# A change to a kernel

A Trainium2 kernel in raw Bass. Each change is traced through the code before it is run; then its result is given, and at the end why.

## The inputs

The reference program's inputs, by name, type and shape:

~~~text
x: float32 [16, 128, 256]
ctx_512: float32 [16, 128, 128]
itok_BxS2xS_0_7: int32 [16, 128, 128]
L0_attn_Wq: float32 [256, 256]
L0_attn_bq: float32 [256]
L0_attn_Wk: float32 [256, 256]
L0_attn_bk: float32 [256]
L0_attn_Wv: float32 [256, 256]
L0_attn_bv: float32 [256]
L0_attn_Wo: float32 [256, 256]
L0_attn_bo: float32 [256]
L0_xattn_proj_in: float32 [8, 512, 256]
L0_xattn_proj_out: float32 [8, 256, 512]
L0_ffn_weight: float32 [256, 256]
~~~

## The kernel

This version passes the check below. Parts that the changes do not touch are left out, as marked.

~~~python
from contextlib import ExitStack
import concourse.bass as bass
from concourse import mybir
ALU = mybir.AluOpType
ACT = mybir.ActivationFunctionType
AX_X = mybir.AxisListType.X
F32 = mybir.dt.float32
BF16 = mybir.dt.bfloat16
F16 = mybir.dt.float16
I32 = mybir.dt.int32
P = 128
BATCH, SEQ, D = 16, 128, 256
HEADS = 16
DH = D // HEADS
TOPK = 32
EXPERTS, HIDDEN = 8, 512
CD = D // P
CH = HIDDEN // P
UB = 2
UT = UB * SEQ
UNITS = BATCH // UB
HG = P // DH
GROUPS = HEADS // HG
TILES = UB * GROUPS
QB = P // HG
BLOCKS = SEQ // QB
FREE_BLOCKS = TOPK // QB
HALF = BLOCKS // 2
VW = DH + 1
SCALE = DH ** -0.5
EPS = 1e-5
MASKED = -1e30
TAKEN = -3e38
ROUND = 1.5 * 2.0 ** 23
QPOS, QNEG = 7, 8
RING_STEPS = 2 * EXPERTS
STAGED = 2
EXPONENT = 1 << 23
def block_at(j):
    return QB * j * (j + 1) // 2
def prob_at(j):
    return 64 * j if j < HALF else 64 * HALF + P * (j - HALF)
S_COLS = block_at(BLOCKS)
P_COLS = prob_at(BLOCKS)
SEL_FROM = prob_at(FREE_BLOCKS)
ROUNDS = TOPK // 8
STAGES = 2 * ROUNDS - 1
SEL_GROUP = (BLOCKS - FREE_BLOCKS) // 2
SEL_STEPS = 2 * STAGES
def expert_steps():
    steps = [("L1", 0, 0), ("L1", 0, 1)]
    for e in range(1, EXPERTS):
        steps += [("L1", e, 0), ("L2", e - 1, 0), ("L1", e, 1), ("L2", e - 1, 1)]
    return steps + [("L2", EXPERTS - 1, 0), ("L2", EXPERTS - 1, 1)]
SLOTS = 4 * EXPERTS
LAG = 11
PREP_SLOTS = 6
def build_schedule(iteration):
    steps = expert_steps()
    at = [[] for _ in range(SLOTS + 4)]
    def put(slot, engine, name, off, *args):
        at[slot].append((engine, name, off, args))
    for s in range(SLOTS):
        kind, e, i = steps[(s - LAG) % SLOTS]
        put(s, "pe", kind, 1 if s >= LAG else 2, e, i)
        if kind == "L1":
            put(s, "act", "relu", 1 if s >= LAG else 2, e, i)
            put(s, "pool", "h_low", 1 if s >= LAG else 2, e, i)
        kind, e, i = steps[(s - LAG - 2) % SLOTS]
        if kind == "L2":
            put(s, "dve", "gated_sum", 1 if s >= LAG + 2 else 2, e, i)
    for k in range(TILES):
        b = 8 * k
        put(b, "dve", "first_max", 0, k)
        put(b + 1, "act", "exp", 0, k)
        for r in range(STAGES):
            put(b + 1 + r // 2, "dve", "select", 0, k, r)
        put(b + 5, "dve", "keep", 0, k)
        n, s = (k + 1 if k < TILES - 1 else 0), b + 4
        put(s, "pe", "scores", 0 if k < TILES - 1 else -1, n)
        put(s + 1, "act", "copy_scores", 0 if k < TILES - 1 else -1, n)
        off, b = (0, b + 8) if k < TILES - 1 else (1, 0)
        b -= 1 if off == 0 else 0
        for half in range(2):
            put(b + half, "pe", "turn_probs", off, k, half)
            put(b + half, "act", "copy_probs", off, k, half)
        put(b + 3, "pe", "attend", off, k)
        put(b + (5 if off == 0 else 4), "dve", "normalise", off, k)
    put(0, "sp", "load_ctx", 1)
    put(0, "sp", "load_x", 1)
    put(4, "pe", "v", 0)
    put(4, "act", "copy_v", 0)
    put(5, "sp", "load_xt", -1)
    put(3, "pool", "x_plus_bo", 1)
    put(5, "pe", "turn_o", 1)
    put(5, "act", "copy_ot", 1)
    put(6, "pe", "out_proj", 1)
    put(6, "dve", "ln1_stats", 1)
    put(6, "pool", "rstd", 1, 0)
    put(7, "dve", "ln1_apply", 1)
    put(8, "pe", "turn_x1", 1)
    put(8, "act", "x1t_high", 1)
    put(8, "dve", "x1t_low", 1)
    for b in range(UB):
        put(4 + b, "dve", "gate_sums", 1, b)
    put(15, "dve", "gate_scale", 1)
    put(13, "dve", "ln2_stats", 2)
    put(13, "pool", "rstd", 2, 1)
    put(15, "dve", "ln2_apply", 2)
    put(16, "pe", "turn_x2", 2)
    put(16, "act", "x2t_high", 2)
    put(16, "dve", "x2t_low", 2)
    put(17, "pe", "hadamard", 2)
    put(17, "dve", "quantise", 2)
    put(18, "act", "to_q4", 2)
    put(20, "pe", "turn_q4", 2)
    put(20, "act", "copy_q4t", 2)
    put(21, "pe", "ffn", 2)
    put(22, "dve", "ln3_stats", 2)
    put(22, "pool", "rstd", 2, 2)
    put(23, "dve", "ln3_apply", 2)
    put(23, "sp", "store", 2)
    put(19, "pe", "q", -1)
    put(19, "act", "copy_q", -1)
    put(22, "pe", "k", -1)
    put(22, "act", "copy_k", -1)
    for k in range(TILES):
        put(22 + k, "pool", "spread_q", -1, k)
    for e in range(EXPERTS):
        for engine, name, after in (("sp", "load_w", 0), ("act", "w_squares", 0), ("pe", "w_sum", 2),
                                    ("dve", "w_scale", 3), ("act", "w_high", 3), ("dve", "w1_low", 5),
                                    ("pool", "w2_low", 5)):
            it, slot = divmod(PREP_SLOTS * e + after, SLOTS)
            if it == iteration:
                put(slot, engine, name, it, e)
    if iteration == 0:
        put(4, "act", "ffn_abs", 0)
        put(5, "pe", "ffn_sum", 0)
        put(6, "dve", "ffn_ternary", 0)
    return [x for slot in at for x in slot]
SCHEDULE = build_schedule(None)
FIRST_SCHEDULES = {0: build_schedule(0), 1: build_schedule(1)}
FIRST_LOOP, LAST_LOOP = 2, UNITS - 2
ITERATIONS = UNITS + 2
def decoder_layer(nc, x, xt, ctx_w, itok, wqt, bq, wkt, bk, wvt, bv, wot, bo, w1t, w2t, ffnt,
                  c_ident, c_hadamard, c_causal, c_heads, out):
    with ExitStack() as stack:
        def sb(name, shape, dt=F32):
            return stack.enter_context(nc.sbuf_tensor(name, shape, dt))
        def sem(name):
            return stack.enter_context(nc.semaphore(name))
        def bank(name):
            return stack.enter_context(nc.psum_tensor(name, [P, 512], F32))
        wq_sb, wk_sb, wv_sb, wo_sb = (sb(n, [P, CD, D]) for n in ("wq_sb", "wk_sb", "wv_sb", "wo_sb"))
        bq_sb, bk_sb, bv_sb = (sb(n, [P, CD]) for n in ("bq_sb", "bk_sb", "bv_sb"))
        bo_sb = sb("bo_sb", [P, D])
        w1_hi, w1_lo = (sb(n, [P, EXPERTS, CD, HIDDEN], F16) for n in ("w1_hi", "w1_lo"))
        w2_hi, w2_lo = (sb(n, [P, EXPERTS, CH, D], F16) for n in ("w2_hi", "w2_lo"))
        w1_raw = sb("w1_raw", [P, STAGED, CD, HIDDEN])
        w2_raw = sb("w2_raw", [P, STAGED, CH, D])
        w_sq = sb("w_sq", [P, EXPERTS, 2])
        w_ms = sb("w_ms", [P, EXPERTS, 2])
        w_half = sb("w_half", [P, EXPERTS, 2], I32)
        w_pow = sb("w_pow", [P, EXPERTS, 2])
        w_inv = sb("w_inv", [P, EXPERTS, 2])
        w_undo = sb("w_undo", [P, EXPERTS])
        had_sb = sb("had_sb", [P, CD, D])
        had_h = sb("had_h", [P, CD, D], F16)
        ffn_sb = sb("ffn_sb", [P, CD, D])
# ... lines 170 to 180 left out
        kt_sb = sb("kt_sb", [P, GROUPS, UT])
        q_spread = sb("q_spread", [P, TILES, BLOCKS, HG, QB])
        v_sb = sb("v_sb", [P, UB * HEADS, VW])
        s_sb = sb("s_sb", [P, 2, S_COLS])
# ... lines 185 to 201 left out
        rstd = sb("rstd", [P, 3, UB])
# ... lines 203 to 211 left out
        gate = sb("gate", [P, UB, EXPERTS])
        h_raw = sb("h_raw", [P, 2, 2, UT])
        h_hi, h_lo = sb("h_hi", [P, 2, CH, UT], F16), sb("h_lo", [P, 2, CH, UT], F16)
        acc = sb("acc", [P, UB, D])
# ... lines 216 to 225 left out
        ps_z = [bank("ps_z0"), bank("ps_z1")]
        ps_o = [bank("ps_o0"), bank("ps_o1")]
        misc_h = ps_misc[:, :].bitcast(BF16)
        s_const, s_qk, s_vo, s_ffnw = sem("s_const"), sem("s_qk"), sem("s_vo"), sem("s_ffnw")
        w_loaded = [sem(f"w_loaded{i}") for i in range(STAGED)]
        w_squared, w_summed, w_step, w_high_ready, w_low_step, w2_low_ready, w_undo_step, had_cast = (
            sem(n) for n in ("w_squared", "w_summed", "w_step", "w_high_ready", "w_low_step", "w2_low_ready",
                             "w_undo_step", "had_cast"))
        s_xt, s_x, s_ctx, s_store = sem("xt_loaded"), sem("x_loaded"), sem("ctx_loaded"), sem("out_stored")
        zeroed, pool_const, cast_done, ffn_prep, ffn_abs, ffn_sum = (
            sem("zeroed"), sem("pool_const"), sem("cast_done"), sem("ffn_prep"), sem("ffn_abs"), sem("ffn_sum"))
        q_ready, k_ready, v_ready, s_ready, pt_ready, pv_ready = (
            sem(n) for n in ("q_ready", "k_ready", "v_ready", "s_ready", "pt_ready", "pv_ready"))
        ot_ready, y_ready, x1t_ready, l1_done, l2_done = (
            sem(n) for n in ("ot_ready", "y_ready", "x1t_ready", "l1_done", "l2_done"))
        x2t_ready, xh_ready, q4t_ready, f_ready = (
            sem(n) for n in ("x2t_ready", "xh_ready", "q4t_ready", "f_ready"))
        q_copied, k_copied, v_copied, s_copied, pt_copied, ot_copied = (
            sem(n) for n in ("q_copied", "k_copied", "v_copied", "s_copied", "pt_copied", "ot_copied"))
        x1t_high, x2t_high, q4t_copied, relu_done, e_ready, q4_ready = (
            sem(n) for n in ("x1t_high", "x2t_high", "q4t_copied", "relu_done", "e_ready", "q4_ready"))
        x1t_low, x2t_low, w1_low_ready = sem("x1t_low"), sem("x2t_low"), sem("w1_low_ready")
        max_ready, nmax_ready, sel_step, p_ready, rsum_ready, o_ready = (
            sem(n) for n in ("max_ready", "nmax_ready", "sel_step", "p_ready", "rsum_ready", "o_ready"))
        t1_ready, t3_ready, gate_summed, gate_ready, acc_done, x1_ready, x2_ready, out_ready = (
            sem(n) for n in ("t1_ready", "t3_ready", "gate_summed", "gate_ready", "acc_done", "x1_ready",
                             "x2_ready", "out_ready"))
        stat_step = [sem(f"stat_step{i}") for i in range(3)]
        dve_held, pool_held = sem("dve_held"), sem("pool_held")
        quant_step, inv_ready, f_scaled = sem("quant_step"), sem("inv_ready"), sem("f_scaled")
        spread_ready, xb_ready, h_low_done = sem("spread_ready"), sem("xb_ready"), sem("h_low_done")
        eps_added = [sem(f"eps_added{i}") for i in range(3)]
        rstd_ready = [sem(f"rstd_ready{i}") for i in range(3)]
        MISC = {
            "q": (q_copied, 1, lambda k: 1), "k": (k_copied, 1, lambda k: 1), "v": (v_copied, 1, lambda k: 1),
            "attend": (o_ready, TILES, lambda k: k + 1), "turn_o": (ot_copied, 1, lambda k: 1),
            "out_proj": (t1_ready, 1, lambda k: 1), "turn_x1": (x1t_low, 1, lambda k: 1),
            "turn_x2": (x2t_low, 1, lambda k: 1),
            "hadamard": (quant_step, 4, lambda k: 3), "turn_q4": (q4t_copied, 1, lambda k: 1),
            "ffn": (f_scaled, 1, lambda k: 1),
        }
        def walk(engine, step, eng):
            def iteration(u, inside):
                for e, name, off, args in (SCHEDULE if inside else FIRST_SCHEDULES.get(u, SCHEDULE)):
                    if e == engine and (inside or 0 <= u - off < UNITS):
                        step(name, u - off, off, *args)
            for u in range(-1, FIRST_LOOP):
                iteration(u, False)
            with eng.Fori(FIRST_LOOP, LAST_LOOP + 1) as u:
                iteration(u, True)
            for u in range(LAST_LOOP + 1, ITERATIONS):
                iteration(u, False)
        def wait(eng, s, value):
            if not isinstance(value, int) or value > 0:
                eng.wait_ge(s, value)
        block = stack.enter_context(nc.Block())
        @block.sync
        def _(sp):
            def rows(a):
                return a.rearrange("(c p) n -> p c n", p=P)
            def load_xt(v):
                wait(sp, v_ready, v)
                sp.dma_start(xt_sb[:, :, :], rows(xt)[:, :, bass.ds(v * UT, UT)]).then_inc(s_xt, 16)
            def step(name, v, off, *args):
                if name == "load_xt":
                    if not isinstance(v, int) or v > 0:
                        load_xt(v)
                elif name == "load_x":
                    wait(sp, xb_ready, v)
                    sp.dma_start(x_sb[:, :, :], x.rearrange("b s d -> s b d")[:, bass.ds(v * UB, UB), :])\
                        .then_inc(s_x, 16)
                elif name == "load_ctx":
                    wait(sp, gate_summed, UB * v)
                    sp.dma_start(ctx_sb[:, :, :], ctx_w.rearrange("b s k -> s b k")[:, bass.ds(v * UB, UB), :])\
                        .then_inc(s_ctx, 16)
                    sp.dma_start(itok_sb[:, :, :], itok.rearrange("b s k -> s b k")[:, bass.ds(v * UB, UB), :])\
                        .then_inc(s_ctx, 16)
                elif name == "load_w":
                    e, = args
                    wait(sp, w1_low_ready, e - STAGED + 1)
                    wait(sp, w2_low_ready, e - STAGED + 1)
                    sp.dma_start(w1_raw[:, e % STAGED, :, :], rows(w1t[e])).then_inc(w_loaded[e % STAGED], 16)
                    sp.dma_start(w2_raw[:, e % STAGED, :, :], rows(w2t[e])).then_inc(w_loaded[e % STAGED], 16)
                elif name == "store":
                    sp.wait_ge(out_ready, v + 1)
                    sp.dma_start(out.rearrange("b s d -> s b d")[:, bass.ds(v * UB, UB), :], out_sb[:, :, :])\
                        .then_inc(s_store, 16)
# ... lines 313 to 324 left out
            walk("sp", step, sp)
            sp.wait_ge(s_store, 16 * (UNITS + 1))
        CONSTS = 5 * 16
        @block.gpsimd
        def _(pool):
            nc.gpsimd.memset(minus_half[:, :], -0.5)
            nc.gpsimd.memset(ones[:, :], 1.0)
            nc.gpsimd.memset(v_sb[:, :, DH:VW], 1.0)
            nc.gpsimd.memset(pt_sb[:, :, :, :, :], 0.0).then_inc(pool_const, 1)
            pool.wait_ge(s_const, CONSTS)
            def step(name, v, off, *args):
                if name == "spread_q":
                    k, = args
                    b, g = divmod(k, GROUPS)
                    pool.wait_ge(q_copied, v + 1)
                    wait(pool, s_ready, 2 * (TILES * (v - 1) + k) + 2)
                    q_in = qt_sb[:, g, b * SEQ:(b + 1) * SEQ].rearrange("p (j a q) -> p j a q", a=1, q=QB)
                    nc.gpsimd.tensor_tensor(
                        q_spread[:, k, :, :, :], q_in.broadcast_to([P, BLOCKS, HG, QB]),
                        head_mask[:, :].rearrange("p (a h c) -> p a h c", a=1, c=1).broadcast_to([P, BLOCKS, HG, QB]),
                        ALU.mult).then_inc(spread_ready, 1)
                elif name == "x_plus_bo":
                    pool.wait_ge(s_x, 16 * (v + 1))
                    if isinstance(v, int) and v == 0:
                        pool.wait_ge(s_vo, 64)
                    wait(pool, t1_ready, v)
                    for b in range(UB):
                        last = nc.gpsimd.tensor_tensor(xb_sb[:, b, :], x_sb[:, b, :], bo_sb[:, :], ALU.add)
                    last.then_inc(xb_ready, 1)
                elif name == "h_low":
                    e, z = args
                    i = RING_STEPS * v + 2 * e + z
                    pool.wait_ge(relu_done, 2 * i + 2)
                    wait(pool, l2_done, RING_STEPS * v + 2 * e - 2)
                    nc.gpsimd.tensor_tensor(h_lo[:, e % 2, 2 * z:2 * z + 2, :], h_raw[:, z, :, :],
                                            h_hi[:, e % 2, 2 * z:2 * z + 2, :], ALU.subtract)\
                        .then_inc(h_low_done, 1)
                elif name == "w2_low":
                    e, = args
                    raw, hi = w2_raw[:, e % STAGED, :, :], w2_hi[:, e, :, :]
                    pool.wait_ge(w_high_ready, e + 1)
                    nc.gpsimd.tensor_scalar(raw, raw, w_pow[:, e, 1:2], 1.0, ALU.mult, ALU.mult)\
                        .then_inc(w_low_step, 1)
                    pool.wait_ge(w_low_step, e + 1)
                    nc.gpsimd.tensor_tensor(w2_lo[:, e, :, :], raw, hi, ALU.subtract).then_inc(w2_low_ready, 1)
                elif name == "rstd":
                    i, = args
                    pool.wait_ge(stat_step[i], 2 * (v + 1))
                    pool.sem_inc(pool_held, 1)
                    nc.gpsimd.tensor_scalar(var_eps[:, i, :], meanvar[:, i, :, 1], EPS, None, ALU.add)\
                        .then_inc(eps_added[i], 1)
                    pool.wait_ge(eps_added[i], v + 1)
                    nc.gpsimd.tensor_tensor(rstd[:, i, :], var_eps[:, i, :], minus_half[:, :], ALU.pow)\
                        .then_inc(rstd_ready[i], 1)
            walk("pool", step, pool)
        @block.scalar
        def _(act):
            act.wait_ge(s_const, CONSTS)
            act.activation(ident_h[:, :], ident[:, :], ACT.Copy)
            act.activation(causal_h[:, :], causal[:, :], ACT.Copy).then_inc(cast_done, 1)
            def step(name, v, off, *args):
                n = TILES * v + args[0] if name in ("exp", "copy_scores", "copy_probs") else None
                if name == "copy_q" or name == "copy_k":
# ... lines 388 to 390 left out
                    if name == "copy_q":
                        wait(act, spread_ready, TILES * v)
                    for g in range(GROUPS):
                        last = act.activation(dst[:, g, :], ps_misc[:, g * UT:(g + 1) * UT], ACT.Identity,
# ... lines 395 to 400 left out
                elif name == "copy_scores":
                    k, = args
                    wait(act, p_ready, n - 1)
                    act.wait_ge(s_ready, 2 * n + 1)
                    act.activation(s_sb[:, k % 2, block_at(HALF):S_COLS], ps_hi[:, 0:S_COLS - block_at(HALF)],
# ... lines 406 to 409 left out
                elif name == "exp":
                    k, = args
                    act.wait_ge(nmax_ready, n + 1)
                    wait(act, p_ready, n - 1)
                    wait(act, pt_ready, 2 * n - 2)
                    for j in range(BLOCKS):
                        m = QB * (j + 1)
# ... lines 417 to 421 left out
                elif name == "copy_probs":
                    k, half = args
                    rows = P if half else P // 2
                    act.wait_ge(pt_ready, 2 * n + half + 1)
                    wait(act, pv_ready, n - 1)
                    act.activation(
                        pt_sb[0:rows, k % 2, :, HALF * half:HALF * (half + 1), :].rearrange("p h j q -> p j h q"),
# ... lines 429 to 444 left out
                elif name == "relu":
                    e, z = args
                    i = RING_STEPS * v + 2 * e + z
                    act.wait_ge(l1_done, i + 1)
                    wait(act, l2_done, RING_STEPS * v + 2 * e - 2)
                    act.activation(h_hi[:, e % 2, 2 * z:2 * z + 2, :],
                                   ps_z[z][:, :].rearrange("p (c t) -> p c t", c=2), ACT.Relu)\
                        .then_inc(relu_done, 1)
                    wait(act, h_low_done, i - 1)
                    act.activation(h_raw[:, z, :, :],
                                   ps_z[z][:, :].rearrange("p (c t) -> p c t", c=2), ACT.Relu)\
# ... lines 456 to 467 left out
                elif name == "w_high":
                    e, = args
                    act.wait_ge(w_step, 3 * (e + 1))
                    act.activation(w1_hi[:, e, :, :], w1_raw[:, e % STAGED, :, :], ACT.Copy,
                                   scale=w_pow[:, e, 0:1])
# ... lines 473 to 483 left out
        def _(pe):
            misc_before = [None]
            def take_misc(name, v, off, k=0):
                if misc_before[0] is not None:
                    s, per_unit, count, v0, off0, k0 = misc_before[0]
                    if not isinstance(v, int) and isinstance(v0, int):
                        v0 = v + (off - off0 - 1)
                    elif isinstance(v, int) and not isinstance(v0, int):
                        v0 = LAST_LOOP - off0
                    pe.wait_ge(s, v0 * per_unit + count(k0))
                misc_before[0] = (*MISC[name], v, off, k)
            def project(w, ready):
                for g in range(GROUPS):
                    for c in range(CD):
                        last = pe.matmul(ps_misc[:, g * UT:(g + 1) * UT], w[:, c, g * P:(g + 1) * P],
                                         xt_sb[:, c, :], start=c == 0, stop=c == CD - 1)
                last.then_inc(ready, 1)
            def rows_by(lhs_parts, rhs, ready):
                terms = [(lhs, c) for c in range(CD) for lhs in lhs_parts]
                for b in range(UB):
                    for n, (lhs, c) in enumerate(terms):
                        last = pe.matmul(ps_misc[:, b * D:(b + 1) * D], lhs[:, c, b * SEQ:(b + 1) * SEQ],
                                         rhs[:, c, :], start=n == 0, stop=n == len(terms) - 1)
                last.then_inc(ready, 1)
            def turn(src, idn, ready, dst):
                for c in range(CD):
                    for b in range(UB):
                        last = pe.transpose(dst[:, c * UT + b * SEQ:c * UT + (b + 1) * SEQ],
                                            src[:, b, c * P:(c + 1) * P], idn[:, :])
                last.then_inc(ready, 1)
            def step(name, v, off, *args):
# ... lines 515 to 531 left out
                elif name == "scores":
# ... lines 533 to 539 left out
                    for half, ps in ((1, ps_hi), (0, ps_lo)):
                        wait(pe, s_copied, 2 * n - half)
                        base, end = block_at(HALF * half), block_at(HALF * (half + 1))
                        pe.matmul(ps[:, 0:end - base], ident_h[:, :], causal_h[:, base:end], start=True, stop=True,
# ... lines 544 to 551 left out
                elif name == "turn_probs":
                    k, half = args
                    n = TILES * v + k
                    pe.wait_ge(p_ready, n + 1)
                    wait(pe, pt_copied, 2 * n + half)
                    for i in range(HALF):
                        at = prob_at(HALF * half + i)
                        last = pe.transpose(ps_pt[:, i * P:(i + 1) * P], p_sb[:, k % 2, at:at + P], ident[:, :])
                    last.then_inc(pt_ready, 1)
                elif name == "attend":
                    k, = args
                    n = TILES * v + k
                    b, g = divmod(k, GROUPS)
                    pe.wait_ge(pt_copied, 2 * n + 2)
                    pe.wait_ge(v_copied, v + 1)
# ... lines 567 to 569 left out
                    last.then_inc(pv_ready, 1)
                elif name == "turn_o":
                    pe.wait_ge(o_ready, TILES * (v + 1))
                    turn(o_sb, ident, ot_ready, ps_misc)
                elif name == "out_proj":
                    pe.wait_ge(ot_copied, v + 1)
                    rows_by([ot_sb], wo_sb, y_ready)
                elif name == "turn_x1":
                    pe.wait_ge(x1_ready, v + 1)
                    turn(x1, ident, x1t_ready, ps_misc)
                elif name == "L1":
                    e, z = args
                    i = RING_STEPS * v + 2 * e + z
                    if e == 0 and z == 0:
                        pe.wait_ge(x1t_low, v + 1)
                    if off == 2 or isinstance(v, int):
                        pe.wait_ge(w1_low_ready, e + 1)
                    wait(pe, relu_done, 2 * i - 2)
                    for d in range(2):
                        at = (2 * z + d) * P
                        terms = [(w, x, c) for c in range(CD) for w, x in ((w1_lo, x1t_hi), (w1_hi, x1t_lo),
                                                                           (w1_hi, x1t_hi))]
                        for n, (w, x, c) in enumerate(terms):
                            last = pe.matmul(ps_z[z][:, d * UT:(d + 1) * UT], w[:, e, c, at:at + P], x[:, c, :],
                                             start=n == 0, stop=n == len(terms) - 1)
                    last.then_inc(l1_done, 1)
                elif name == "L2":
                    e, b = args
                    i = RING_STEPS * v + 2 * e + b
                    if off == 2 or isinstance(v, int):
                        pe.wait_ge(w2_low_ready, e + 1)
                    pe.wait_ge(h_low_done, RING_STEPS * v + 2 * e + 2)
                    wait(pe, acc_done, i - 1)
                    if isinstance(v, int) and v == 0 and e == 0:
                        pe.wait_ge(*((w_step, 3 * EXPERTS - 2), (ffn_prep, 1))[b])
                    terms = [(h, w, c) for c in range(CH) for h, w in ((h_lo, w2_hi), (h_hi, w2_lo), (h_hi, w2_hi))]
                    for n, (h, w, c) in enumerate(terms):
                        last = pe.matmul(ps_o[b][:, 0:D], h[:, e % 2, c, b * SEQ:(b + 1) * SEQ], w[:, e, c, :],
                                         start=n == 0, stop=n == len(terms) - 1)
                    last.then_inc(l2_done, 1)
                elif name == "w_sum":
                    e, = args
                    pe.wait_ge(w_squared, e + 1)
                    wait(pe, w_step, 3 * e - 2)
                    pe.matmul(ps_o[0][:, 0:2], ones[:, :], w_sq[:, e, :], start=True, stop=True)\
                        .then_inc(w_summed, 1)
                elif name == "turn_x2":
                    pe.wait_ge(x2_ready, v + 1)
                    turn(x2, ident, x2t_ready, ps_misc)
                elif name == "hadamard":
                    pe.wait_ge(x2t_low, v + 1)
                    pe.wait_ge(had_cast, 1)
                    rows_by([x2t_lo, x2t_hi], had_h, xh_ready)
                elif name == "turn_q4":
                    pe.wait_ge(q4_ready, v + 1)
                    turn(q4, ident_h, q4t_ready, misc_h)
                elif name == "ffn":
                    pe.wait_ge(q4t_copied, v + 1)
                    pe.wait_ge(ffn_prep, 3)
                    rows_by([q4t], tern_sb, f_ready)
            pe.wait_ge(s_qk, 32)
            walk("pe", step, pe)
        @block.vector
        def _(dve):
            V = nc.vector
            def layernorm_stats(i, src, v):
                for b in range(UB):
                    last = V.bn_stats(stats[:, i, b, :], src[:, b, :])
                last.then_inc(stat_step[i], 1)
                dve.wait_ge(stat_step[i], 2 * v + 1)
                dve.sem_inc(dve_held, 1)
                for b in range(UB):
                    last = V.bn_aggr(meanvar[:, i, b, :], stats[:, i, b, :])
                last.then_inc(stat_step[i], 1)
            def layernorm_apply(i, dst, src, v, ready):
                dve.wait_ge(rstd_ready[i], v + 1)
                for b in range(UB):
                    last = V.tensor_scalar(dst[:, b, :], src[:, b, :], meanvar[:, i, b, 0:1], rstd[:, i, b:b + 1],
                                           ALU.subtract, ALU.mult)
                last.then_inc(ready, 1)
            def step(name, v, off, *args):
                if name == "first_max":
                    k, = args
                    n = TILES * v + k
                    dve.wait_ge(s_copied, 2 * n + 2)
                    wait(dve, e_ready, n - 1)
                    dve.sem_inc(dve_held, 1)
                    for j in range(BLOCKS):
# ... lines 658 to 662 left out
                elif name == "select":
                    k, r = args
                    n = TILES * v + k
                    if r == 0:
                        wait(dve, p_ready, n)
                    for i, j in enumerate(range(FREE_BLOCKS, BLOCKS)):
                        m = QB * (j + 1)
# ... lines 670 to 683 left out
                elif name == "keep":
# ... lines 685 to 687 left out
                    dve.wait_ge(sel_step, SEL_STEPS * (n + 1))
                    wait(dve, pt_ready, 2 * n - 2)
                    V.scalar_tensor_tensor(p_sb[:, k % 2, SEL_FROM:P_COLS], taken[:, SEL_FROM:P_COLS], TAKEN,
                                           e_sb[:, k % 2, SEL_FROM:P_COLS], ALU.is_equal, ALU.mult)\
                        .then_inc(p_ready, 1)
                elif name == "normalise":
# ... lines 694 to 696 left out
                    dve.wait_ge(pv_ready, n + 1)
                    wait(dve, ot_ready, v)
                    pv = ps_misc[:, 0:HG * VW].rearrange("p (h c) -> p h c", c=VW)
                    V.reciprocal(rsum[:, :], pv[:, :, DH]).then_inc(rsum_ready, 1)
# ... lines 701 to 722 left out
                elif name == "gate_scale":
                    dve.wait_ge(gate_summed, UB * (v + 1))
                    dve.wait_ge(w_undo_step, 2)
                    wait(dve, acc_done, RING_STEPS * v)
                    undo = w_undo[:, :].rearrange("p (b e) -> p b e", b=1).broadcast_to([P, UB, EXPERTS])
                    V.tensor_tensor(gate[:, :, :], gate_raw[:, :, :], undo, ALU.mult).then_inc(gate_ready, 1)
                elif name in ("x1t_low", "x2t_low"):
                    high, hi, lo, done = ((x1t_high, x1t_hi, x1t_lo, x1t_low) if name == "x1t_low"
# ... lines 731 to 734 left out
                elif name == "ffn_ternary":
                    dve.wait_ge(ffn_sum, 1)
                    V.tensor_scalar(wscale[:, :], ps_o[1][:, 0:D], 1.0 / D, 1e-5, ALU.mult, ALU.max)\
                        .then_inc(ffn_prep, 1)
                    dve.wait_ge(ffn_prep, 1)
                    for c in range(CD):
                        V.scalar_tensor_tensor(tmp_a[:, c, :], wscale[:, :], 0.5, ffn_sb[:, c, :], ALU.mult,
                                               ALU.is_lt)
                        last = V.scalar_tensor_tensor(tmp_b[:, c, :], wscale[:, :], -0.5, ffn_sb[:, c, :], ALU.mult,
                                                      ALU.is_gt)
                    last.then_inc(ffn_prep, 1)
                    dve.wait_ge(ffn_prep, 2)
                    V.tensor_tensor(tern_sb[:, :, :], tmp_a[:, :, :], tmp_b[:, :, :], ALU.subtract)\
                        .then_inc(ffn_prep, 1)
                elif name == "w1_low":
                    e, = args
                    dve.wait_ge(w_high_ready, e + 1)
                    for c in range(CD):
                        last = V.scalar_tensor_tensor(w1_lo[:, e, c, :], w1_raw[:, e % STAGED, c, :],
                                                      w_pow[:, e, 0:1], w1_hi[:, e, c, :], ALU.mult, ALU.subtract)
                    last.then_inc(w1_low_ready, 1)
                elif name == "w_scale":
                    e, = args
                    dve.wait_ge(w_summed, e + 1)
                    V.tensor_scalar(w_ms[:, e, :], ps_o[0][:, 0:2], 1.0 / (HIDDEN * D), 1e-36, ALU.mult, ALU.max)\
                        .then_inc(w_step, 1)
                    dve.wait_ge(w_step, 3 * e + 1)
                    V.tensor_scalar(w_half[:, e, :], w_ms[:, e, :].bitcast(I32), 24, None, ALU.logical_shift_right)\
                        .then_inc(w_step, 1)
                    dve.wait_ge(w_step, 3 * e + 2)
                    V.tensor_scalar(w_pow[:, e, :].bitcast(I32), w_half[:, e, :], -float(EXPONENT),
                                    190.0 * EXPONENT, ALU.mult, ALU.add).then_inc(w_step, 1)
                    if e == EXPERTS - 1:
                        dve.wait_ge(w_step, 3 * EXPERTS)
                        V.tensor_scalar(w_inv[:, :, :].bitcast(I32), w_pow[:, :, :].bitcast(I32), -1.0,
                                        254.0 * EXPONENT, ALU.mult, ALU.add).then_inc(w_undo_step, 1)
                        dve.wait_ge(w_undo_step, 1)
                        V.tensor_tensor(w_undo[:, :], w_inv[:, :, 0], w_inv[:, :, 1], ALU.mult)\
                            .then_inc(w_undo_step, 1)
                elif name == "gated_sum":
                    e, b = args
                    i = RING_STEPS * v + 2 * e + b
                    dve.wait_ge(l2_done, i + 1)
                    if e == 0:
                        dve.wait_ge(gate_ready, v + 1)
                        wait(dve, x2_ready, v)
                    else:
                        dve.wait_ge(acc_done, i - 1)
                    prev = x1 if e == 0 else acc
                    V.scalar_tensor_tensor(acc[:, b, :], ps_o[b][:, 0:D], gate[:, b, e:e + 1], prev[:, b, :],
                                           ALU.mult, ALU.add).then_inc(acc_done, 1)
                elif name == "ln2_stats":
                    dve.wait_ge(acc_done, RING_STEPS * (v + 1))
                    layernorm_stats(1, acc, v)
                elif name == "ln2_apply":
                    layernorm_apply(1, x2, acc, v, x2_ready)
                elif name == "quantise":
                    dve.wait_ge(xh_ready, v + 1)
                    xh = ps_misc[:, :].rearrange("p (b n) -> p b n", b=UB)
                    V.tensor_reduce(amax[:, :], xh, AX_X, ALU.max, apply_absolute_value=True)\
                        .then_inc(quant_step, 1)
                    dve.wait_ge(quant_step, 4 * v + 1)
                    V.tensor_scalar(xscale[:, :], amax[:, :], 1e-5, 1.0 / QPOS, ALU.max, ALU.mult)\
                        .then_inc(quant_step, 1)
                    dve.wait_ge(quant_step, 4 * v + 2)
                    V.reciprocal(xscale_inv[:, :], xscale[:, :]).then_inc(inv_ready, 1)
                    dve.wait_ge(inv_ready, v + 1)
                    for b in range(UB):
                        last = V.tensor_scalar(rounded[:, b, :], xh[:, b, :], xscale_inv[:, b:b + 1], ROUND,
                                               ALU.mult, ALU.add)
                    last.then_inc(quant_step, 1)
                    dve.wait_ge(quant_step, 4 * v + 3)
                    V.tensor_scalar(clipped[:, :, :], rounded[:, :, :], ROUND - QNEG, ROUND + QPOS, ALU.max,
                                    ALU.min).then_inc(quant_step, 1)
                elif name == "ln3_stats":
                    dve.wait_ge(f_ready, v + 1)
                    for b in range(UB):
# ... lines 812 to 817 left out
                    layernorm_stats(2, t3, v)
                elif name == "ln3_apply":
                    dve.wait_ge(s_store, 16 * (v + 1))
                    layernorm_apply(2, out_sb, t3, v, out_ready)
# ... lines 822 to 826 left out
_INPUTS = ["x", "xt", "ctx_w", "itok", "wqt", "bq", "wkt", "bk", "wvt", "bv", "wot", "bo", "w1t", "w2t", "ffnt",
           "c_ident", "c_hadamard", "c_causal", "c_heads"]
def kernel(x, ctx_512, itok_BxS2xS_0_7, L0_attn_Wq, L0_attn_bq, L0_attn_Wk, L0_attn_bk, L0_attn_Wv, L0_attn_bv,
# ... lines 830 to 837 left out
    def by_chunk(bias):
        return np.asarray(bias).reshape(CD, P).T
# ... lines 840 to 856 left out
    args = [nc.dram_tensor(n, a.shape, mb.dt.from_np(a.dtype), kind="ExternalInput").ap() for n, a in arrays.items()]
    out = nc.dram_tensor("out", (BATCH, SEQ, D), mb.dt.float32, kind="ExternalOutput").ap()
# ... lines 859 to 862 left out
~~~

## The check

Each version is built for the chip and then run in the instruction-level simulator with its race detector on. The run must end, and the outputs must be finite and agree with the reference within bounds. A version can fail by a data race, a semaphore race, a deadlock, NaN or inf, wrong values, a read of memory that it has not written, or a refusal by the build. The simulator fills memory that was never written with NaN and refuses most reads of bytes that still belong to an earlier tile. The race detector takes semaphore waits and drains, with what follows from them, as order. Queue order serves between TensorE's matmuls and transposes, except in the row-tile case below; on another engine it does not order a compute instruction's write after an earlier compute instruction's read, whatever the distance. It also counts as data races, when nothing orders them, two engines on one PSUM bank and 32-partition quadrant, reads included; two matmuls from different row tiles of one tiling mode into one bank and quadrant; and two Pool instructions in which different Q7 cores both read or both write the same 16 partitions, the cores being counted from each operand's start partition. A wait on an engine's compute instruction covers its earlier compute instructions. Most reads of SBUF or PSUM bytes last written under another tensor's name are refused, padding included.

## Change 1, to the kernel above

~~~diff
--- before.py
+++ after.py
@@ -53,95 +53,118 @@
         steps += [("L1", e, 0), ("L2", e - 1, 0), ("L1", e, 1), ("L2", e - 1, 1)]
     return steps + [("L2", EXPERTS - 1, 0), ("L2", EXPERTS - 1, 1)]
 SLOTS = 4 * EXPERTS
-LAG = 11
+STEADY = {
+    "lag": 11,
+    "gated_sum": 2,
+    "exp": 1, "select": 1, "pace": 1, "keep": 5, "scores": 1, "scores_next_unit": 2, "copy_scores": 1, "turn_probs": 7, "attend": 10,
+    "normalise": 11,
+    "v": 4, "x_plus_bo": 3, "gate_sums": 4, "turn_o": 5, "out_proj": 6, "ln1_stats": 6, "ln1_apply": 7,
+    "turn_x1": 8, "gate_scale": 13,
+    "ln2_stats": 13, "ln2_apply": 15, "turn_x2": 16, "hadamard": 17, "quantise": 17, "to_q4": 18, "turn_q4": 20,
+    "ffn": 21, "ln3_stats": 22, "ln3_apply": 23,
+    "q": 19, "k": 22, "spread_q": 22,
+}
+DRAINING = STEADY | {}
+FILLING = STEADY | {"gate_scale": 15, "scores": 4, "scores_next_unit": 4, "attend": 10, "normalise": 12}
 PREP_SLOTS = 6
+PREP = {"load_w": 0, "w_squares": 0, "w_sum": 2, "w_scale": 3, "w_high": 3, "w1_low": 5, "w2_low": 5}
 def build_schedule(iteration):
+    slot = STEADY if iteration is None else FILLING if iteration < FIRST_LOOP else DRAINING
     steps = expert_steps()
-    at = [[] for _ in range(SLOTS + 4)]
-    def put(slot, engine, name, off, *args):
-        at[slot].append((engine, name, off, args))
+    placed = []
+    def put(s, engine, name, off, *args):
+        placed.append((s, (engine, name, off, args)))
+    lag = slot["lag"]
     for s in range(SLOTS):
-        kind, e, i = steps[(s - LAG) % SLOTS]
-        put(s, "pe", kind, 1 if s >= LAG else 2, e, i)
+        kind, e, i = steps[(s - lag) % SLOTS]
+        off = 1 if s >= lag else 2
+        put(s, "pe", kind, off, e, i)
         if kind == "L1":
-            put(s, "act", "relu", 1 if s >= LAG else 2, e, i)
-            put(s, "pool", "h_low", 1 if s >= LAG else 2, e, i)
-        kind, e, i = steps[(s - LAG - 2) % SLOTS]
+            put(s, "act", "relu", off, e, i)
+            put(s, "pool", "h_low", off, e, i)
+        s_sum = lag + slot["gated_sum"]
+        kind, e, i = steps[(s - s_sum) % SLOTS]
         if kind == "L2":
-            put(s, "dve", "gated_sum", 1 if s >= LAG + 2 else 2, e, i)
+            put(s, "dve", "gated_sum", 1 if s >= s_sum else 2, e, i)
     for k in range(TILES):
-        b = 8 * k
+        b = (SLOTS // TILES) * k
         put(b, "dve", "first_max", 0, k)
-        put(b + 1, "act", "exp", 0, k)
+        put(b + slot["exp"], "act", "exp", 0, k)
         for r in range(STAGES):
-            put(b + 1 + r // 2, "dve", "select", 0, k, r)
-        put(b + 5, "dve", "keep", 0, k)
-        n, s = (k + 1 if k < TILES - 1 else 0), b + 4
-        put(s, "pe", "scores", 0 if k < TILES - 1 else -1, n)
-        put(s + 1, "act", "copy_scores", 0 if k < TILES - 1 else -1, n)
-        off, b = (0, b + 8) if k < TILES - 1 else (1, 0)
-        b -= 1 if off == 0 else 0
-        for half in range(2):
-            put(b + half, "pe", "turn_probs", off, k, half)
-            put(b + half, "act", "copy_probs", off, k, half)
-        put(b + 3, "pe", "attend", off, k)
-        put(b + (5 if off == 0 else 4), "dve", "normalise", off, k)
+            put(b + slot["select"] + r // 2 * slot["pace"], "dve", "select", 0, k, r)
+        put(b + slot["keep"], "dve", "keep", 0, k)
+        if k < TILES - 1:
+            s, off, n = b + slot["scores"], 0, k + 1
+        else:
+            s, off, n = b + slot["scores_next_unit"], -1, 0
+        put(s, "pe", "scores", off, n)
+        put(s + slot["copy_scores"], "act", "copy_scores", off, n)
+        for name in ("turn_probs", "turn_probs2", "attend", "normalise"):
+            s = b + (slot["turn_probs"] + 1 if name == "turn_probs2" else slot[name])
+            off = 0
+            if k == TILES - 1:
+                s, off = max(s - SLOTS, 0), 1
+            if name[:4] == "turn":
+                half = int(name == "turn_probs2")
+                put(s, "pe", "turn_probs", off, k, half)
+                put(s, "act", "copy_probs", off, k, half)
+            else:
+                put(s, "pe" if name == "attend" else "dve", name, off, k)
     put(0, "sp", "load_ctx", 1)
     put(0, "sp", "load_x", 1)
-    put(4, "pe", "v", 0)
-    put(4, "act", "copy_v", 0)
-    put(5, "sp", "load_xt", -1)
-    put(3, "pool", "x_plus_bo", 1)
-    put(5, "pe", "turn_o", 1)
-    put(5, "act", "copy_ot", 1)
-    put(6, "pe", "out_proj", 1)
-    put(6, "dve", "ln1_stats", 1)
-    put(6, "pool", "rstd", 1, 0)
-    put(7, "dve", "ln1_apply", 1)
-    put(8, "pe", "turn_x1", 1)
-    put(8, "act", "x1t_high", 1)
-    put(8, "dve", "x1t_low", 1)
+    put(slot["v"], "pe", "v", 0)
+    put(slot["v"], "act", "copy_v", 0)
+    put(slot["v"] + 1, "sp", "load_xt", -1)
+    put(slot["x_plus_bo"], "pool", "x_plus_bo", 1)
     for b in range(UB):
-        put(4 + b, "dve", "gate_sums", 1, b)
-    put(15, "dve", "gate_scale", 1)
-    put(13, "dve", "ln2_stats", 2)
-    put(13, "pool", "rstd", 2, 1)
-    put(15, "dve", "ln2_apply", 2)
-    put(16, "pe", "turn_x2", 2)
-    put(16, "act", "x2t_high", 2)
-    put(16, "dve", "x2t_low", 2)
-    put(17, "pe", "hadamard", 2)
-    put(17, "dve", "quantise", 2)
-    put(18, "act", "to_q4", 2)
-    put(20, "pe", "turn_q4", 2)
-    put(20, "act", "copy_q4t", 2)
-    put(21, "pe", "ffn", 2)
-    put(22, "dve", "ln3_stats", 2)
-    put(22, "pool", "rstd", 2, 2)
-    put(23, "dve", "ln3_apply", 2)
-    put(23, "sp", "store", 2)
-    put(19, "pe", "q", -1)
-    put(19, "act", "copy_q", -1)
-    put(22, "pe", "k", -1)
-    put(22, "act", "copy_k", -1)
+        put(slot["gate_sums"] + b, "dve", "gate_sums", 1, b)
+    put(slot["turn_o"], "pe", "turn_o", 1)
+    put(slot["turn_o"], "act", "copy_ot", 1)
+    put(slot["out_proj"], "pe", "out_proj", 1)
+    put(slot["ln1_stats"], "dve", "ln1_stats", 1)
+    put(slot["ln1_stats"], "pool", "rstd", 1, 0)
+    put(slot["ln1_apply"], "dve", "ln1_apply", 1)
+    put(slot["turn_x1"], "pe", "turn_x1", 1)
+    put(slot["turn_x1"], "act", "x1t_high", 1)
+    put(slot["turn_x1"], "dve", "x1t_low", 1)
+    put(slot["gate_scale"], "dve", "gate_scale", 1)
+    put(slot["ln2_stats"], "dve", "ln2_stats", 2)
+    put(slot["ln2_stats"], "pool", "rstd", 2, 1)
+    put(slot["ln2_apply"], "dve", "ln2_apply", 2)
+    put(slot["turn_x2"], "pe", "turn_x2", 2)
+    put(slot["turn_x2"], "act", "x2t_high", 2)
+    put(slot["turn_x2"], "dve", "x2t_low", 2)
+    put(slot["hadamard"], "pe", "hadamard", 2)
+    put(slot["quantise"], "dve", "quantise", 2)
+    put(slot["to_q4"], "act", "to_q4", 2)
+    put(slot["turn_q4"], "pe", "turn_q4", 2)
+    put(slot["turn_q4"], "act", "copy_q4t", 2)
+    put(slot["ffn"], "pe", "ffn", 2)
+    put(slot["ln3_stats"], "dve", "ln3_stats", 2)
+    put(slot["ln3_stats"], "pool", "rstd", 2, 2)
+    put(slot["ln3_apply"], "dve", "ln3_apply", 2)
+    put(slot["ln3_apply"], "sp", "store", 2)
+    put(slot["q"], "pe", "q", -1)
+    put(slot["q"], "act", "copy_q", -1)
+    put(slot["k"], "pe", "k", -1)
+    put(slot["k"], "act", "copy_k", -1)
     for k in range(TILES):
-        put(22 + k, "pool", "spread_q", -1, k)
+        put(slot["spread_q"] + k, "pool", "spread_q", -1, k)
     for e in range(EXPERTS):
-        for engine, name, after in (("sp", "load_w", 0), ("act", "w_squares", 0), ("pe", "w_sum", 2),
-                                    ("dve", "w_scale", 3), ("act", "w_high", 3), ("dve", "w1_low", 5),
-                                    ("pool", "w2_low", 5)):
-            it, slot = divmod(PREP_SLOTS * e + after, SLOTS)
+        for engine, name in (("sp", "load_w"), ("act", "w_squares"), ("pe", "w_sum"), ("dve", "w_scale"),
+                             ("act", "w_high"), ("dve", "w1_low"), ("pool", "w2_low")):
+            it, s = divmod(PREP_SLOTS * e + PREP[name], SLOTS)
             if it == iteration:
-                put(slot, engine, name, it, e)
+                put(s, engine, name, it, e)
     if iteration == 0:
         put(4, "act", "ffn_abs", 0)
         put(5, "pe", "ffn_sum", 0)
         put(6, "dve", "ffn_ternary", 0)
-    return [x for slot in at for x in slot]
-SCHEDULE = build_schedule(None)
-FIRST_SCHEDULES = {0: build_schedule(0), 1: build_schedule(1)}
+    return [step for _, step in sorted(placed, key=lambda x: x[0])]
 FIRST_LOOP, LAST_LOOP = 2, UNITS - 2
 ITERATIONS = UNITS + 2
+SCHEDULE = build_schedule(None)
+SCHEDULES = {u: build_schedule(u) for u in (-1, 0, 1, UNITS, UNITS + 1)}
 def decoder_layer(nc, x, xt, ctx_w, itok, wqt, bq, wkt, bk, wvt, bv, wot, bo, w1t, w2t, ffnt,
                   c_ident, c_hadamard, c_causal, c_heads, out):
     with ExitStack() as stack:
@@ -266,7 +289,7 @@
         }
         def walk(engine, step, eng):
             def iteration(u, inside):
-                for e, name, off, args in (SCHEDULE if inside else FIRST_SCHEDULES.get(u, SCHEDULE)):
+                for e, name, off, args in (SCHEDULE if inside else SCHEDULES.get(u, SCHEDULE)):
                     if e == engine and (inside or 0 <= u - off < UNITS):
                         step(name, u - off, off, *args)
             for u in range(-1, FIRST_LOOP):
@@ -599,12 +622,13 @@
                     if off == 2 or isinstance(v, int):
                         pe.wait_ge(w2_low_ready, e + 1)
                     pe.wait_ge(h_low_done, RING_STEPS * v + 2 * e + 2)
-                    wait(pe, acc_done, i - 1)
+                    wait(pe, acc_done, i - 3)
                     if isinstance(v, int) and v == 0 and e == 0:
                         pe.wait_ge(*((w_step, 3 * EXPERTS - 2), (ffn_prep, 1))[b])
                     terms = [(h, w, c) for c in range(CH) for h, w in ((h_lo, w2_hi), (h_hi, w2_lo), (h_hi, w2_hi))]
                     for n, (h, w, c) in enumerate(terms):
-                        last = pe.matmul(ps_o[b][:, 0:D], h[:, e % 2, c, b * SEQ:(b + 1) * SEQ], w[:, e, c, :],
+                        last = pe.matmul(ps_o[b][:, (e % 2) * D:(e % 2 + 1) * D],
+                                         h[:, e % 2, c, b * SEQ:(b + 1) * SEQ], w[:, e, c, :],
                                          start=n == 0, stop=n == len(terms) - 1)
                     last.then_inc(l2_done, 1)
                 elif name == "w_sum":
@@ -781,7 +805,7 @@
                     else:
                         dve.wait_ge(acc_done, i - 1)
                     prev = x1 if e == 0 else acc
-                    V.scalar_tensor_tensor(acc[:, b, :], ps_o[b][:, 0:D], gate[:, b, e:e + 1], prev[:, b, :],
+                    V.scalar_tensor_tensor(acc[:, b, :], ps_o[b][:, (e % 2) * D:(e % 2 + 1) * D], gate[:, b, e:e + 1], prev[:, b, :],
                                            ALU.mult, ALU.add).then_inc(acc_done, 1)
                 elif name == "ln2_stats":
                     dve.wait_ge(acc_done, RING_STEPS * (v + 1))
~~~

### Trace

**Step 1. Hunks in order.**
- H1: `LAG` becomes `STEADY`, `FILLING` and `DRAINING` dicts. In `STEADY` these slots differ from before: scores at b+1 (was b+4), next-unit scores at b+2, normalise b+11 (was b+12), `gate_scale` 13 (was 15). The last tile's turns both land at slot 0, its attend at 2 and its normalise at 3. The step list is a stable sort by slot.
- H2: `SCHEDULES` covers -1, 0, 1, UNITS and UNITS+1; `walk` uses it.
- H3: L2's wait goes from `acc_done, i - 1` to `acc_done, i - 3`, and its output moves to columns `(e % 2) * D` of `ps_o[b]`.
- H4: `gated_sum` reads the same half of `ps_o[b]`.

**Step 2. Scores moved early (H1).** Does `copy_scores` for tile k+1 at slot 8k+2 stall on a later step? It waits `p_ready, n - 1`, met by the keep of tile k-1, which is 8 slots before the current tile's keep at 8k+5. No cycle. The PE's printed `wait(pe, s_copied, 2 * n - half)` asks for the preceding copy, at slot 8k-6 for most tiles. Next-unit scores sit at slot 26, after q (19), k (22) and the first `spread_q` (22). `spread_q` waits on `s_ready` of the previous unit's same tile; the last of those scores is at slot 17. No deadlock is seen. Part of scores is left out, so nothing is claimed about those lines.

**Step 3. Turns and misc bank (H1).** For k = 3, `turn_probs` gives 31-32 = -1, clamped to 0, and the second half gives 0. PE order is half 0, then half 1, and each waits `pt_copied, 2 * n + half`; ACT copies half 0, then half 1. This advances. Attend at 2 is followed by normalise at 3, then v at 4, which through `take_misc` waits `o_ready`. DVE reaches that normalise at slot 3. In `FILLING`, attend at 2 and normalise at 4 are consistent too. In both schedules the last misc user of an iteration is attend k=2 at slot 26, so the transition formula `v0 = v + (off - off0 - 1)` sees the same offsets.

**Step 4. gate_scale at 13 (H1).** Could it overwrite `gate` while it is still used? The last gated sums of the previous unit are at slots 11 and 12, and `wait(dve, acc_done, RING_STEPS * v)` closes it. In iteration 1, `FILLING` keeps 15, and w_scale of expert 7 falls at 6*7+3 = 45, slot 13 of iteration 1, so `w_undo_step` reaches 2 first. Closed.

**Step 5. Half-bank columns (H3, H4).** Writer and reader agree: e even uses 0:256, e odd 256:512, each 1 KiB of a 2 KiB bank. Does `start=n == 0` on one half harm the other? The Trainium skill says that a first matmul clears written bits over the whole bank and quadrants, but not data. The other half's group has already finished all its matmuls, since PE takes them in order, so nothing still accumulates there. Values survive this point. Reuse of the same half: L2(e,b) waits for acc_done ≥ i-3, meaning that index i-4 = (e-2,b) is done. Correct for bytes. For i = 2 at v = 0 the wait is dropped, and that half has not been used by an L2 yet.

**Step 6. The two halves share a bank.** What orders L2(e,b) after `gated_sum` (e-1,b), index i-2, which reads the other half of the same bank? The old `i - 1` did exactly that. The new `i - 3` reaches only index i-4. The PSUM page of the Trainium skill states that two engines in one bank and 32-partition quadrant at once collide even on disjoint columns. Both accesses span 128 partitions, hence all four quadrants. Another wait could still cover it, so a trip is traced.

Slots: step t runs at (t+11) mod 32, its sum at (t+13) mod 32. For expert 6, b=1: t = 29, so L2 is at slot 8 and its sum at slot 10. For expert 7, b=1: t = 31, so L2 is at slot 10. Thus at v:
- L2(7,1): i = 16v+15, waits `acc_done` ≥ 16v+12, so sums through index 11 = (5,1) are done; it writes `ps_o[1][:, 256:512]`.
- `gated_sum`(6,1): index 13, waits only `l2_done` ≥ 16v+14 and `acc_done` ≥ 16v+12; it reads `ps_o[1][:, 0:256]`.

**Step 7. Indirect order for that pair.** In slot 10 the L2 is the first PE step, since the expert loop is placed before the tiles, so attend at 10 comes after it. Earlier PE waits would have to name a DVE instruction at or after the sum of slot 10:
- `turn_probs` k=0 at 7 and 8 waits `p_ready` from keep at slot 5.
- `turn_x1` at 8 waits `x1_ready` from slot 7, and `take_misc` asks for `t1_ready` of that unit, which feeds slot 7's apply.
- scores at 9 wait on ACT's earlier copies and pool's spreads.
- L2(7,1) itself waits `h_low_done` ≥ 16v+16, from pool step h_low(7,1) at slot 7. That waits `relu_done` and `l2_done` ≥ 16v+12; relu(7,1), also at slot 7, waits `l1_done` and `l2_done`. Neither chain names a sum of index 13.

ACT and pool by slot 7 have waited only on DVE work of earlier slots (first max, stats, keep). In the reverse direction, the sum waits for L2(6,1), not L2(7,1), so it is not forced before or after it. Nothing printed orders the pair. L2(7,0) at 9 against the sum (6,0) at 8 has the same shortage in its own wait: index 14, 14-3 = 11, against the needed 13.

**Step 8. Prep users of ps_o.** `w_sum` writes `ps_o[0][:, 0:2]`, and the first L2(0,0) at v=0 still waits `w_step, 3 * EXPERTS - 2`; L2(0,1) waits `ffn_prep`. These remain covered.

**Step 9. Forecast.** The schedule rewrite shows no cycle, and the arithmetic stays right since the halves are disjoint. The fault is in L2's weakened wait: the PE write of one half of `ps_o[b]` and the DVE read of the other half, same bank and quadrants, have no order, most plainly for L2(7,1) against the sum (6,1). The race detector counts this as a bank conflict. A data race is expected.

Verdict before the run: it fails with a data race (chance of passing: 4 in 100).

### Result

The version failed with a data race.

~~~text
PsumBankConflict: PSUM bank conflict (core 0): PE WRITE(ps_o0) and the earlier DVE READ(ps_o0) both use PSUM bank 6, partitions 0-31, and nothing orders them: the earlier instruction is DVE instruction #399 and engine PE is only synchronized with DVE instructions through #393.
Prior Instruction I-5139 : DVE TensorScalarPtr wait:S[gate_ready]>=1 out=[dt.float32@acc_set:[[512, 128], [1, 256]]] in=[dt.float32@ps_o0_set:[[512, 128], [1, 256]], dt.float32@gate_set:[[16, 128], [1, 1]], dt.float32@x1_set:[[512, 128], [1, 256]]] op0=AluOpType.mult reverse0=False op1=AluOpType.add reverse1=False apply_transpose=False is_tensor_scalar_addr=False is_scalar_tensor_tensor=True is_tensor_tensor_scan=False negate_second_output=False  update:S[acc_done]++1
Current Instruction I-1976 :  PE Matmult wait:S[h_low_done]>=4 out=[dt.float32@ps_o0_set+256:[[512, 128], [1, 256]]] in=[dt.float16@w2_hi_set+1024:[[8192, 128], [1, 256]], dt.float16@h_lo_set+1024:[[2048, 128], [1, 128]]] start_tensor_calc=True stop_tensor_calc=False tile_size=(128, 128) tile_position=(0, 0) 
~~~

## Trying a fix

Step 6 found this. PE's h_low_done>=4 at +256 is L2(1,0), v=0, i=2: i - 3 is negative, so its wait vanishes. DVE #399, gate_ready>=1, is gated_sum(0,0), index 0, beyond PE's known #393. Restoring i - 1 orders the shared bank; new halves and schedules stay.

~~~diff
--- before.py
+++ after.py
@@ -623,5 +623,5 @@
                         pe.wait_ge(w2_low_ready, e + 1)
                     pe.wait_ge(h_low_done, RING_STEPS * v + 2 * e + 2)
-                    wait(pe, acc_done, i - 3)
+                    wait(pe, acc_done, i - 1)
                     if isinstance(v, int) and v == 0 and e == 0:
                         pe.wait_ge(*((w_step, 3 * EXPERTS - 2), (ffn_prep, 1))[b])
~~~

L2 at index i now waits for sums through i-2, the last reader of its bank; for i=2 that is acc_done >= 1. The tightest late pair, L2(7,1) and sum (6,1), shares slot 10, but the sum needs only L2(6,1) from slot 8, so no cycle appears. The alternating halves remain. The main risk is a second fault from the moved scores, whose lines are partly left out. Chance of passing: 86 in 100.

The patched version passed the check.

The run confirms that `i - 1` cures the conflict; the patched version was not run on a chip. It gives up the overlap of L2(e,b) with `gated_sum`(e-1,b), so the halves stay but no longer let L2 run ahead. In the forecast, "the sum needs only L2(6,1)" is false: sum (6,1) also waits `acc_done` ≥ 16v+12, which names only DVE's own earlier sums, so its conclusion of no cycle stands. The schedule hunks passed only together with the patch.

## Why change 1 failed

The rule that decides the case, from the check and the Trainium skill's PSUM page: two engines may not be in one bank and quadrant unordered, whatever the columns. Before the change `i - 1`, kept for the reuse of the same columns, gave that order. A chip is exposed too: whenever timing makes the two overlap, `PSUM_COLLISION` is raised and the read can return wrong data (not run).

The trace in hindsight. Steps 6 and 7 decided it and hold: the new wait "reaches only index i-4", and for the pair traced nothing printed orders the read of index i-2.

The pair worked out, L2(7,1) against sum (6,1), recounts correctly: index 13 needs `acc_done` ≥ 16v+14, and the wait gives 16v+12. The message names an earlier pair. Step 5 touched it with "For i = 2 at v = 0 the wait is dropped" but weighed only the bytes; step 6 supplied the bank rule. That the pair at experts 6 and 7 would also have been reported is likely, not run.

Steps 2 and 3 rest partly on left-out lines of scores and normalise. The patched version passed with the moved slots in place, so the deadlocks that those steps ruled out did not appear in the run.

To carry over. When a change splits a PSUM bank into halves for double buffering and relaxes the wait to match, check that any two accesses by different engines to one bank and quadrant are still ordered, whatever columns they touch and reads included. Check this on every trip, the first ones, where the wait value falls to zero or below, included.
